# A change to a kernel

A Trainium2 kernel in raw Bass. Each change is traced through the code before it is run; then its result is given, and at the end why.

## The inputs

From the reference program:

~~~python
kernel_name = 'mk_gps_d2_gnn_r16_9e2c30'
~~~

The reference program's inputs, by name, type and shape:

~~~text
x: float32 [3125, 256]
src: int32 [100000]
dst: int32 [100000]
L0_gnn_Wq: float32 [2, 256, 256]
L0_gnn_Wk: float32 [2, 256, 256]
L0_gnn_Wv: float32 [2, 256, 256]
L0_gnn_Wo: float32 [2, 256, 256]
L0_gnn_ln_g: float32 [2, 256]
L0_gnn_ln_b: float32 [2, 256]
L0_gnn_w1: float32 [256, 1024]
L0_gnn_b1: float32 [1024]
L0_gnn_w2: float32 [1024, 256]
L0_gnn_b2: float32 [256]
L0_mix_w_qkv: float32 [768, 256, 5]
L0_mix_bn_gamma: float32 [768]
L0_mix_bn_beta: float32 [768]
L0_mix_w_dw: float32 [768, 1, 5]
L0_mix_w_pw: float32 [768, 32, 1]
L0_mix_w_res: float32 [256, 512, 1]
L0_mix_b_res: float32 [256]
L0_ffn_attention_mask: float32 [8, 1, 1, 256]
L0_ffn_wr: float32 [256, 1]
L0_ffn_br: float32 [1]
L0_ffn_w1: float32 [256, 1024]
L0_ffn_b1: float32 [1024]
L0_ffn_w2: float32 [1024, 256]
L0_ffn_b2: float32 [256]
L1_gnn_W: float32 [256, 256]
L1_mix_Wq: float32 [4, 256, 256]
L1_mix_Wk: float32 [4, 256, 256]
L1_mix_Wv: float32 [4, 256, 256]
L1_mix_Wo: float32 [4, 256, 256]
L1_mix_bo: float32 [4, 256]
L1_mix_ln1_g: float32 [4, 256]
L1_mix_ln1_b: float32 [4, 256]
L1_mix_W1: float32 [4, 256, 1024]
L1_mix_b1: float32 [4, 1024]
L1_mix_W2: float32 [4, 1024, 256]
L1_mix_b2: float32 [4, 256]
L1_mix_ln2_g: float32 [4, 256]
L1_mix_ln2_b: float32 [4, 256]
L1_ffn_W_gat: float32 [256, 16]
L1_ffn_att_src: float32 [4, 4]
L1_ffn_att_dst: float32 [4, 4]
L1_ffn_b_gat: float32 [16]
L1_ffn_ln_gamma: float32 [16]
L1_ffn_ln_beta: float32 [16]
L1_ffn_W1: float32 [4, 256, 512]
L1_ffn_b1: float32 [4, 512]
L1_ffn_W2: float32 [4, 512, 256]
L1_ffn_b2: float32 [4, 256]
L1_ffn_edge_index: int32 [2, 65536]
~~~

## The kernel

This version passes the check below. Parts that the changes do not touch are left out, as marked.

~~~python
from contextlib import ExitStack, contextmanager
import math
import numpy as np
import concourse.bass as bass
from concourse import mybir
F32 = mybir.dt.float32
I32 = mybir.dt.int32
BF16 = mybir.dt.bfloat16
ALU = mybir.AluOpType
ACT = mybir.ActivationFunctionType
AX = mybir.AxisListType.X
N, D, E = 3125, 256, 100000
P = 125
NT = N // P
ET = E // P
NV = 832
HEADS, DK = 8, 32
ROW = 2 * D
WIDE = HEADS * (DK + 1) + 1
GG = 4
GROUPS = NV // GG
BIG = 1.0e30
SLOTS = 4
TAIL = 112
EC = 65536 // 128
LOWS, HIGHS, WINDOWS, LAST = 64, 49, 25, 3135
TILES, CHUNKS, PAD = 544, 32, 4095 << 12
# ... lines 28 to 34 stand in the diff
ATANH_MAX = 0.5 * math.log((1.0 + MAXNORM) / (1.0 - MAXNORM))
class Names:
    pass
class Fetch:
    def __init__(self, nc, name):
        self.sem, self.due = nc.alloc_semaphore("fetched_" + name), 0
    def start(self, eng, pairs):
        for dst, dram in pairs:
# ... lines 43 to 46 left out
def fetching(*sets):
    def side(block, s):
        @block.sync
        def _(sp):
            for fetch, pairs in sets:
                fetch.start(sp, pairs)
    return side
def together(*sides):
    def side(block, s):
        for one in sides:
            one(block, s)
    return side
COUNT = [0]
@contextmanager
def phase(nc, g, *names):
    COUNT[0] += 1
    sems = [nc.alloc_semaphore(f"{n}_{COUNT[0]}") for n in names]
    with nc.Block() as block:
        yield block, dict(zip(names, sems))
    nc.clear_and_free_semaphores(sems)
    nc.all_engine_barrier()
# ... lines 68 to 74 left out
def before(eng, sem, t, unit=1, more=0, light=False):
# ... lines 76 to 80 left out
class Steps:
    def __init__(self, eng, sem, t=None, per=0):
        self.eng, self.sem, self.t, self.per, self.n = eng, sem, t, per, 0
    def __call__(self, ins):
        self.n += 1
        ins.then_inc(self.sem, 1)
        hold(self.eng, self.sem, self.n if self.t is None else self.t * self.per + self.n)
    def end(self):
        assert self.t is None or self.n == self.per, (self.n, self.per)
# ... lines 90 to 107 left out
    def sb(name, shape, dt=F32):
# ... lines 109 to 114 left out
    g.ident = sb("ident", [128, 128])
# ... lines 116 to 120 left out
    g.cat = sb("cat", [128, 2 * MIX + 64])
# ... lines 122 to 125 left out
    g.stat = sb("stat", [P, 8 * NT])
# ... lines 127 to 129 left out
    g.places = view(38400, E2 // 128).bitcast(I32)
# ... lines 131 to 137 left out
    g.h1 = sb("h1", [128, 2 * MIX])
# ... lines 139 to 141 left out
    g.ps = ctx.enter_context(nc.psum_tensor("ps", [128, 8, 512], F32))
# ... lines 143 to 145 left out
    g.mlp_w, g.proj_w, g.out_w, g.conv_w, g.small_a, g.small_b = (
        Fetch(nc, n) for n in ("mlp", "proj", "out", "conv", "small_a", "small_b"))
    g.h_back = [nc.alloc_semaphore(f"h_back{n}") for n in range(5)]
    g.proj = view(36608, 1536)
    return g
def constants(nc, g):
    with phase(nc, g, "made", "filled", "step") as (block, s):
# ... lines 153 to 159 left out
        def _(pool):
            nc.gpsimd.iota(it, [[1, 128]], base=0, channel_multiplier=0).then_inc(s["made"], 1)
            nc.gpsimd.iota(lane_i, [[1, 1]], base=0, channel_multiplier=1).then_inc(s["made"], 1)
            nc.gpsimd.memset(g.ident[:, :], 0.0).then_inc(s["made"], 1)
            nc.gpsimd.memset(g.ones[:, :], 1.0).then_inc(s["made"], 1)
            nc.gpsimd.memset(g.unit[:, :], 1.0).then_inc(s["made"], 1)
            nc.gpsimd.memset(g.eps[:, :], 1e-5).then_inc(s["made"], 1)
            nc.gpsimd.memset(g.ones_b, 1.0).then_inc(s["made"], 1)
            pool.wait_ge(s["made"], 7)
            nc.gpsimd.affine_select(out=g.ident[:, :], in_=g.ident[:, :], compare_op=ALU.not_equal, fill=1.0,
                                    base=0, pattern=[[-1, 128]], channel_multiplier=1).then_inc(s["filled"], 1)
        @block.vector
        def _(dve):
            V = nc.vector
            step = Steps(dve, s["step"])
            dve.wait_ge(s["made"], 7)
# ... lines 176 to 187 left out
def plan_visits(nc, g, src, dst, d, x, low, first_weights):
# ... lines 189 to 225 left out
    with phase(nc, g, "loaded", "iotas", "step", "key_ready", "key_stored", "key_back", "tau_ready", "gathered",
# ... lines 227 to 241 left out
        def _(sp):
# ... lines 243 to 258 left out
            sp.wait_ge(s["made"], 1)
# ... lines 260 to 283 left out
        def _(dve):
            step = Steps(dve, s["step"])
# ... lines 286 to 329 left out
            V.scalar_tensor_tensor(inn, df, 1.0, inn, ALU.add, ALU.mult).then_inc(s["made"], 1)
# ... lines 331 to 373 left out
def layernorm(nc, g, x, out, gamma=None, beta=None, side=None, counted=False):
    O3 = None if out is None else out.rearrange("p (t n) -> p t n", t=NT)
    mean, var, rstd, shift = (g.stat[:, k * NT:(k + 1) * NT] for k in range(4))
# ... lines 377 to 380 left out
    with phase(nc, g, "step", "counted", "var_ready", "std_ready", "ready", "scaled", "loaded", "side_a", "side_b") as (block, s):
# ... lines 382 to 385 left out
            def _(sp):
                sp.dma_start(g.o[:, 0:D], gamma.partition_broadcast(P)).then_inc(s["loaded"], 16)
                sp.dma_start(g.o[:, D:2 * D], beta.partition_broadcast(P)).then_inc(s["loaded"], 16)
        @block.vector
        def _(dve):
            step = Steps(dve, s["step"])
# ... lines 392 to 405 left out
            V.scalar_tensor_tensor(shift, mean, -1.0, rstd, ALU.mult, ALU.mult).then_inc(s["ready"], 1)
# ... lines 407 to 409 left out
            if gamma is not None:
                dve.wait_ge(s["loaded"], 32)
                for n in range(NT // 5):
                    five = O3[:, 5 * n:5 * n + 5, :]
# ... lines 414 to 423 left out
        def _(act):
# ... lines 425 to 429 left out
            with act.Fori(0, (NT - half) // 5) as i:
                for n in range(5):
                    t = i * 5 + (half + n)
                    nc.scalar.activation(col(out, t, D), col(x, t, D), ACT.Identity, bias=col(shift, t),
                                         scale=col(rstd, t)).then_inc(s["scaled"], 1)
# ... lines 435 to 440 left out
def tile_pass(nc, g, src, nk, outs, loads, finish, scale=None, shift=None, affine=None, hidden=None, bias=False, tables=None,
# ... lines 442 to 449 left out
    h1 = g.h1[:, 0:8 * P].rearrange("p (j r) -> p j r", r=P)
    def up(j):
# ... lines 452 to 494 left out
                act.sem_inc(s["taken"], 2)
# ... lines 496 to 609 left out
                split_bias(nc, g, Steps(dve, s["step"])).then_inc(s["bias"], 2)
# ... lines 611 to 615 left out
    V, (hi, rest, mid) = nc.vector, g.bias_parts
# ... lines 617 to 624 left out
def pair_pass(nc, g, src, H, func, finish, ready, scale=None, shift=None, affine=None, side=None, weave=None,
# ... lines 626 to 632 left out
    h1 = [g.h1[:, j * wide:(j + 1) * wide] if j < 6 else g.cat[:, 1024 + (j - 6) * wide:1024 + (j - 5) * wide] for j in range(nj)]
    def up(j):
# ... lines 635 to 645 left out
    with phase(nc, g, "staged", "turned", "fetched", "up", "act", "down", "kept", "side_a", "side_b", "step", "bias") as (block, s):
# ... lines 647 to 673 left out
        def _(pe):
            places = Places(weave.sum_pair if weave else None)
# ... lines 676 to 712 left out
        def _(dve):
            places = Places(weave.add_pair if weave else None)
# ... lines 715 to 728 left out
            split_bias(nc, g, Steps(dve, s["step"])).then_inc(s["bias"], 1)
# ... lines 730 to 741 left out
class Scatter:
    BATCH = 8
    def __init__(self, nc, rows, places, values):
        self.nc, self.rows, self.places, self.values = nc, rows.rearrange("(n o) -> n o", o=1), places, values
        self.landed = [nc.alloc_semaphore(f"placed{n}_{COUNT[0]}") for n in range(2)]
        self.given = self.base = 0
    def take(self, count):
        first, self.given = self.given, self.given + count
        assert self.given <= EC, self.given
        return first
    def send(self, pool, first, count):
        B = self.BATCH
        for c in range(first, first + count):
            n = c // B
            if c % B == 0 and n >= 2:
                pool.wait_ge(self.landed[n % 2], 16 * B * (n // 2))
            self.nc.gpsimd.indirect_dma_start(self.rows, bass.IndirectOffsetOnAxis(self.places[:, c - self.base:c - self.base + 1], 0),
                                              self.values[:, c - self.base:c - self.base + 1], None).then_inc(self.landed[n % 2], 16)
# ... lines 760 to 767 left out
            def _(sp):
                self.saved.start(sp, [(self.dram[:, n, :], ap[:, EC - TAIL:EC]) for n, ap in enumerate((self.places, self.values))])
        return side
    def bring_back(self, sp, at):
        self.base, self.places, self.values = EC - TAIL, at[:, 0:TAIL].bitcast(I32), at[:, TAIL:2 * TAIL].bitcast(I32)
        self.again.start(sp, [(ap, self.dram[:, n, :]) for n, ap in enumerate((self.places, self.values))])
    def beside(self, count):
        first = self.take(count)
        def side(block, s):
            @block.gpsimd
            def _(pool):
                self.send(pool, first, count)
        return side
# ... lines 781 to 788 left out
    def along(self, count, progress, marks):
        first = self.take(count)
        def side(block, s):
            @block.gpsimd
            def _(pool):
                self.send_along(pool, first, count, s[progress], marks)
        return side
# ... lines 796 to 806 left out
        self.marks = [g.view(at + (3 + n) * EC, EC) for n in range(2)]
# ... lines 808 to 810 left out
        self.count, self.first, self.through = (g.view(at + 128 + 64 * n, 64) for n in range(3))
# ... lines 812 to 819 left out
    def counted(self, V, sem, first=0, last=None):
# ... lines 821 to 830 left out
        first = self.first[:, 0:n]
# ... lines 832 to 913 left out
class RankByHigh(Ranking):
# ... lines 915 to 921 left out
            def _(sp):
                scatter.all_landed(sp)
                sp.dma_start(self.packed, d.by_low.rearrange("(p c) -> p c", p=128)).then_inc(s["loaded"], 16)
            @block.gpsimd
            def _(pool):
                self.triangle(pool, s["tri"])
            @block.vector
            def _(dve):
                V = nc.vector
                step = Steps(dve, s["step"])
                dve.wait_ge(s["loaded"], 16)
                step(V.tensor_scalar(high_i, self.packed, 18, None, ALU.logical_shift_right))
                step(V.tensor_copy(self.key, high_i))
# ... lines 935 to 948 left out
    def add_pair(self, t, place):
        V, q = self.nc.vector, 3 * t + place
# ... lines 951 to 955 left out
        n, places = q - 29, 44
# ... lines 957 to 969 left out
def add_into(ps, dst, coef, width=D):
# ... lines 971 to 975 left out
def split_k(dram, nk):
    return dram.rearrange("(k p) n -> p k n", k=nk)
def w3(buf, nk, n):
    return buf[:, 0:nk * n].rearrange("p (k n) -> p k n", k=nk)
def copy_into(ps, dst, rows=None):
# ... lines 981 to 1004 left out
def mix(nc, g, xn, x, w_qkv, gamma, beta, w_dw, w_pw, w_res, b_res, scatter, next_weights):
# ... lines 1006 to 1013 left out
        def _(act):
            nc.scalar.activation(g.b2, xn, ACT.Square).then_inc(s["squared"], 1)
            act.wait_ge(s["summed"], 1)
            nc.scalar.activation(nq, n2, ACT.Sqrt).then_inc(s["rooted"], 1)
            act.wait_ge(s["ready"], 1)
            nc.scalar.activation(za, n2, ACT.Ln, bias=1.0, scale=1.0)
            nc.scalar.activation(zb, n2, ACT.Ln, bias=1.0, scale=-1.0).then_inc(s["logged"], 1)
# ... lines 1021 to 1023 left out
            step = Steps(dve, s["step"])
# ... lines 1025 to 1029 left out
            V.tensor_scalar(n2, nq, MAXNORM, None, ALU.min).then_inc(s["ready"], 1)
# ... lines 1031 to 1042 left out
        def _(act):
            act.sem_inc(s["staged"], 1)
            with act.Fori(0, NT) as t:
                before(act, s["turned"], t)
                nc.scalar.activation(g.stage[:, 0:D], col(xn, t, D), ACT.Copy, scale=col(s1, t)).then_inc(s["staged"], 1)
# ... lines 1048 to 1050 left out
            pe.sem_inc(s["made"], 1)
# ... lines 1052 to 1066 left out
        def _(dve):
            dve.sem_inc(s["fetched"], 1)
            dve.sem_inc(s["kept"], 1)
            with dve.Fori(0, NT) as t:
                this(dve, s["turned"], t)
                before(dve, s["made"], t)
                nc.vector.tensor_copy(hT, psT).then_inc(s["fetched"], 1)
                this(dve, s["made"], t)
                nc.vector.tensor_copy(H3[:, 0:4, bass.ds(t * P, P)], psA)
                nc.vector.tensor_copy(H3[:, 4:6, bass.ds(t * P, P)], psB).then_inc(s["kept"], 1)
# ... lines 1077 to 1083 left out
        def _(sp):
            for a, b in ((gb, gamma), (bb, beta), (dw, w_dw[2])):
                sp.dma_start(a, b.rearrange("(j p) -> p j", p=128), allow_slow_non_contiguous=True).then_inc(s["loaded"], 16)
            sp.dma_start(brw, b_res.partition_broadcast(P)).then_inc(s["loaded"], 16)
            sp.dma_start(w3(g.w2, 4, D), split_k(w_res, 4)).then_inc(s["loaded"], 16)
            sp.wait_ge(s["zeroed"], 1)
            for q in range(4):
                sp.dma_start(BD[32 * q:32 * q + 32, :, 32 * q:32 * q + 32], w_pw[q]).then_inc(s["placed"], 16)
# ... lines 1092 to 1108 left out
            step = Steps(dve, s["step"])
# ... lines 1110 to 1121 left out
            V.tensor_tensor(sh, bb, sh, ALU.subtract).then_inc(s["ready"], 1)
# ... lines 1123 to 1126 left out
    with ExitStack() as ctx:
        small = g.cat[0:P, 2 * MIX:2 * MIX + 64]
        cat = [g.cat[0:P, 0:2 * MIX], g.h1[0:P, :]]
# ... lines 1130 to 1136 left out
        with phase(nc, g, "taken", "turned", "sq1", "nn1", "sq2", "nn2", "cat_ready", "sq3", "nn3", "out_ready",
# ... lines 1138 to 1182 left out
            def _(act):
                for q in (s["sq1"], s["nn1"], s["sq2"], s["nn2"], s["sq3"], s["nn3"], s["ofetched"], s["taken"]):
                    act.sem_inc(q, 1)
                def take(t, u):
                    two_before(act, s["turned"], t)
                    nc.scalar.copy(hjT[u], H3[:, :, bass.ds(t * P, P)]).then_inc(s["taken"], 1)
# ... lines 1189 to 1270 left out
        def _(act):
            nc.scalar.activation(sq, FT, ACT.Square).then_inc(s["squared"], 1)
            act.wait_ge(s["summed"], 1)
            nc.scalar.activation(nq, n2, ACT.Sqrt).then_inc(s["rooted"], 1)
            act.wait_ge(s["rooted"], 1)
            nc.scalar.activation(za, nq, ACT.Tanh).then_inc(s["tanhed"], 1)
# ... lines 1277 to 1279 left out
            step = Steps(dve, s["step"])
# ... lines 1281 to 1292 left out
        def _(dve):
            program(nc.vector, Steps(dve, s["step"]))
def graph_attention_layer(nc, g, d, Wo, gam, bet, upcoming, scatter, first):
    ps = [[g.ps[0:P, 2 + m + 3 * u, 0:D] for u in range(2)] for m in range(3)]
    wts = [g.w1[:, 0:512], g.w1[:, 512:1024], g.w1[:, 1024:1536]]
    rows = [g.h1[0:P, u * ROW:(u + 1) * ROW] for u in range(2)]
    rest = [g.o[:, u * D:(u + 1) * D] for u in range(2)]
    marks = {}
# ... lines 1301 to 1320 left out
        step = Steps(V, marks["cut"], t, 3)
# ... lines 1322 to 1330 left out
    tile_pass(nc, g, g.h, 2, [(mm_weights(wts[m], D), ps[m]) for m in range(3)], [], split, tables=[(d.kv, rows)], side=side,
              ready=[g.proj_w], also=keep_rows)
# ... lines 1333 to 1338 left out
        def _(sp):
            g.out_w.start(sp, [(w3(g.h1, 2, D), split_k(Wo, 2))])
            if first:
                scatter.bring_back(sp, g.w2)
            for n, back in enumerate(g.h_back):
                sp.dma_start(g.h[:, n * 5 * D:(n + 1) * 5 * D], d.h_kept[:, n * 5 * D:(n + 1) * 5 * D]).then_inc(back, 16)
            for fetch, pairs in upcoming:
                fetch.start(sp, pairs)
        if first:
            @block.scalar
            def _(act):
                act.wait_ge(s["counted"], 1)
                nc.scalar.activation(g.coef[:, 2 * NT:3 * NT], g.coef[:, NT:2 * NT], ACT.Sqrt).then_inc(s["rooted"], 1)
# ... lines 1352 to 1354 left out
            step = Steps(dve, s["step"])
# ... lines 1356 to 1368 left out
        def _(pool):
            nc.gpsimd.dma_start(g.x, d.x_kept).then_inc(s["side_b"], 16)
            pool.wait_ge(s["side_b"], 16)
    down = [g.ps[0:P, 4 + u, 0:D] for u in range(2)]
    add = add_into(down, g.h, g.unit)
# ... lines 1374 to 1381 left out
            def _(pool):
                scatter.again.wait(pool)
                scatter.send(pool, at, count)
# ... lines 1385 to 1388 left out
def edge_attention(nc, g, d):
# ... lines 1390 to 1404 left out
    cat = g.cat
# ... lines 1406 to 1409 left out
    spread = cat[0:HEADS, 1191:1227]
# ... lines 1411 to 1428 left out
    with phase(nc, g, "set", "chain", "one_hot", "picked", "multiplied", "reduced", "turned", "x_kept", "ended", "crossed",
# ... lines 1430 to 1435 left out
        def _(pool):
            for k in range(GROUPS):
                if k >= RG:
                    pool.wait_ge(s["weighed"], k - RG + 1)
                for j in range(GG):
                    v = k * GG + j
                    nc.gpsimd.indirect_dma_start(ring[k % RG][:, j, :], None, d.kv,
                                                 bass.IndirectOffsetOnAxis(g.srcv[:, v:v + 1], 0)).then_inc(got[k % RG], 16)
# ... lines 1444 to 1458 left out
        def _(dve):
# ... lines 1460 to 1489 left out
            def hot(k):
# ... lines 1491 to 1493 left out
                V.tensor_tensor(oh[k % 2].rearrange("p (j n) -> p j n", j=GG), g.iota[0:P, 0:P].unsqueeze(1).to_broadcast(wide),
                                g.relv[:, k * GG:(k + 1) * GG].unsqueeze(2).to_broadcast(wide), ALU.is_equal).then_inc(s["hot"], 1)
            def weigh(k):
# ... lines 1497 to 1501 left out
                V.tensor_tensor(heads(ms[k % 2])[:, :, :, 0:DK],
                                ring[k % RG][:, :, D:ROW].rearrange("p j (h c) -> p j h c", c=DK),
                                a.unsqueeze(3).to_broadcast([P, GG, HEADS, DK]), ALU.mult).then_inc(s["weighed"], 1)
            def local_ends(b):
# ... lines 1506 to 1510 left out
                V.tensor_tensor(ends, local[:, P - 1:P + 1].unsqueeze(2).to_broadcast([128, 2, VB]),
                                g.own_visit.unsqueeze(1).to_broadcast([128, 2, VB]), ALU.mult).then_inc(s["ended"], 1)
            def carry(b):
# ... lines 1514 to 1523 left out
                V.tensor_scalar(drops, g.ident[0:HEADS, 0:HEADS], drop, None, ALU.mult).then_inc(s["carried"], 1)
            def shift(b):
# ... lines 1526 to 1532 left out
                V.tensor_tensor(low, xT, top, ALU.subtract).then_inc(s["shifted"], 1)
            def rescale(b):
# ... lines 1535 to 1539 left out
                if b:
                    dve.wait_ge(s["zeroed"], b * VB)
                bank = flat[0:P, bass.ds(at[0], WIDE - 1)].rearrange("p (h c) -> p h c", c=DK + 1)
                V.tensor_tensor(bank, bank, factor.unsqueeze(2).to_broadcast([P, HEADS, DK + 1]), ALU.mult).then_inc(s["rescaled"], 1)
# ... lines 1544 to 1566 left out
        def _(pe):
# ... lines 1568 to 1586 left out
            def turn(b):
# ... lines 1588 to 1590 left out
                nc.tensor.transpose(psX, score[b % 2], g.ident[0:P, 0:P]).then_inc(s["turned"], 1)
# ... lines 1592 to 1594 left out
            def select(b):
                pe.wait_ge(s["carried"], b + 1)
                nc.tensor.matmul(psS, g.head_own, spread, start=True, stop=True).then_inc(s["selected"], 1)
            def turn_back(b):
                pe.wait_ge(s["shifted"], b + 1)
                nc.tensor.transpose(psA, low, g.ident[:, :]).then_inc(s["turned_back"], 1)
            def factor_row(b):
                pe.wait_ge(s["carried"], b + 1)
                pe.wait_ge(s["shifted"], b + 1)
                nc.tensor.matmul(psF, g.ones[0:HEADS, 0:P], drops, start=True, stop=True).then_inc(s["f_made"], 1)
            def add_up(k):
# ... lines 1606 to 1613 left out
                for j in range(GG):
                    if k * GG + j >= 2:
                        pe.wait_ge(s["zeroed"], k * GG + j - 1)
                    nc.tensor.matmul(flat[0:P, bass.ds(at[j], WIDE)], oh[k % 2][:, j * P:(j + 1) * P], ms[k % 2][:, j, :], start=False,
                                     stop=True, skip_group_check=True).then_inc(s["summed"], 1)
# ... lines 1619 to 1635 left out
        def _(act):
# ... lines 1637 to 1642 left out
            def factors(b):
# ... lines 1644 to 1647 left out
                nc.scalar.activation(factor, psF, ACT.Exp, scale=first_row).then_inc(s["factors"], 1)
            def weights(b):
# ... lines 1650 to 1652 left out
                nc.scalar.activation(weight, psA, ACT.Exp, scale=SCALE).then_inc(s["weights"], 1)
                if b >= 2:
                    act.wait_ge(s["z_kept"], SG * (b - 1))
                nc.scalar.activation(weight_z[b % 2], psA, ACT.Exp, scale=SCALE).then_inc(s["weights_z"], 1)
            def evict(k):
# ... lines 1658 to 1666 left out
                for j in range(GG):
# ... lines 1668 to 1670 left out
                    nc.scalar.copy(flat[0:P, bass.ds(clean[j], WIDE)], zeros[:, 0:WIDE]).then_inc(s["zeroed"], 1)
                    nc.scalar.copy(g.sums_all[:, bass.ds(home[j], WIDE)], flat[0:P, bass.ds(bank[j], WIDE)]).then_inc(s["evicted"], 1)
            def keep_z(k):
# ... lines 1674 to 1678 left out
                nc.scalar.copy(heads(ms[k % 2])[:, :, :, DK], a).then_inc(s["z_kept"], 1)
# ... lines 1680 to 1695 left out
def routed_ffn(nc, g, a, d, scatter):
    xn, x = g.h, g.x
    layernorm(nc, g, x, xn, side=together(scatter.beside(12), fetching(
        (g.mlp_w, big_weights(g, a["L0_ffn_w1"], a["L0_ffn_w2"])), (g.small_b, small_weights(g, a["L0_ffn_b1"], a["L0_ffn_b2"])))))
# ... lines 1700 to 1704 left out
    def take(n):
        at[0] += n
        return g.view(at[0] - n, n, P)
# ... lines 1708 to 1713 left out
    marks, through, zeros, tri = take(2 * NT), take(NT), take(NT), take(P)
    products, X3 = (b.rearrange("p (t n) -> p t n", t=NT) for b in (g.b2, xn))
    with phase(nc, g, "loaded", "step", "tri", "counted", "summed", "marked", "placed") as (block, s):
        @block.gpsimd
        def _(pool):
            nc.gpsimd.affine_select(out=tri, in_=g.ones[0:P, 0:P], compare_op=ALU.is_gt, fill=0.0, base=0, pattern=[[1, P]],
                                    channel_multiplier=-1).then_inc(s["tri"], 1)
        scatter.beside(40)(block, s)
        @block.sync
        def _(sp):
            sp.dma_start(wr, a["L0_ffn_wr"].rearrange("n o -> (n o)").partition_broadcast(P)).then_inc(s["loaded"], 16)
            sp.dma_start(br, a["L0_ffn_br"].partition_broadcast(P)).then_inc(s["loaded"], 16)
        @block.tensor
        def _(pe):
            for n in range(8):
                pe.wait_ge(s["counted"], n + 1)
                nc.tensor.matmul(g.ps[0:P, n % 2, 0:16], g.ones[0:P, 0:P], count, start=True, stop=True).then_inc(s["summed"], 1)
            pe.wait_ge(s["marked"], 1)
            pe.wait_ge(s["tri"], 1)
            nc.tensor.matmul(g.ps[0:P, 2, 0:2 * NT], g.ones[0:P, 0:P], marks, start=True, stop=True)
            nc.tensor.matmul(g.ps[0:P, 3, 0:NT], tri, marks[:, NT:2 * NT], start=True, stop=True).then_inc(s["placed"], 1)
        @block.vector
        def _(dve):
            V = nc.vector
            step = Steps(dve, s["step"])
# ... lines 1739 to 1754 left out
            def search(key, at, first, n0):
                step(V.memset(at, first))
                for n, size in enumerate((4096.0, 256.0, 16.0, 1.0)):
# ... lines 1758 to 1760 left out
                    V.tensor_reduce(count, cmp, AX, ALU.add).then_inc(s["counted"], 1)
# ... lines 1762 to 1771 left out
            V.tensor_scalar(marks[:, 0:NT], low, base[:, 1:2], None, ALU.is_gt)
            V.tensor_scalar(marks[:, NT:2 * NT], low, base[:, 1:2], None, ALU.is_equal).then_inc(s["marked"], 1)
            dve.wait_ge(s["placed"], 1)
            step(V.tensor_reduce(less, g.ps[0:P, 2, 0:NT], AX, ALU.add))
            step(V.tensor_copy(above, g.ps[0:P, 2, NT:2 * NT]))
            step(V.tensor_tensor_scan(through, above, zeros, 0.0, ALU.add, ALU.max))
            step(V.tensor_tensor(through, through, above, ALU.subtract))
            step(V.scalar_tensor_tensor(through, through, less, g.ps[0:P, 3, 0:NT], ALU.add, ALU.add))
            step(V.scalar_tensor_tensor(below, through, float(K1), marks[:, NT:2 * NT], ALU.is_lt, ALU.mult))
            step(V.tensor_tensor(below, below, marks[:, 0:NT], ALU.add))
# ... lines 1782 to 1788 stand in the diff
def mixer_out(g, a, l):
    return [(w3(g.cat[:, 1024:1536], 2, D), split_k(a["L1_mix_Wo"][l], 2))]
def mixer_small(g, a, l):
    return per_row(g, a["L1_mix_ln1_g"][l], a["L1_mix_ln1_b"][l]) + [(g.brow[:, :], a["L1_mix_bo"][l].partition_broadcast(3))]
def before_layer(g, a, l):
    return fetching((g.small_a, mixer_small(g, a, l)), (g.out_w, mixer_out(g, a, l)),
                    (g.mlp_w, big_weights(g, a["L1_mix_W1"][l], a["L1_mix_W2"][l])))
def graph_convolution(nc, g, a, d, scatter):
    layernorm(nc, g, g.x, g.h, side=together(scatter.beside(12), before_layer(g, a, 0)))
    ps = [g.ps[0:P, 4 + u, 0:D] for u in range(2)]
# ... lines 1799 to 1811 stand in the diff
        step = Steps(V, marks["cut"], t, 3)
        step(V.tensor_scalar(hi, ps[u], col(g.dinv, t), None, ALU.mult))
        step(V.scalar_tensor_tensor(rest[u], ps[u], col(g.dinv, t), hi, ALU.mult, ALU.subtract))
        step(V.tensor_copy(mid, rest[u]))
        step.end()
        return V.tensor_tensor(lo, rest[u], mid, ALU.subtract)
    tile_pass(nc, g, g.h, 2, [(mm_weights(g.cat, D), ps)], [], to_table, ready=[g.conv_w],
              tables=[(d.pieces, pieces)], side=side)
    return Convolution(nc, g, d, scatter)
class Convolution:
    RG = 3
    def __init__(self, nc, g, d, scatter):
        self.nc, self.g, self.d, self.scatter = nc, g, d, scatter
        self.acc = g.x
        W = 3 * D
        self.rows = [g.view(32000 + n * W // 2, W // 2, P).bitcast(BF16) for n in range(self.RG * GG)]
        self.oh = [g.cat[0:P, 256 * n:256 * n + 250].bitcast(BF16) for n in range(2)]
        self.bank = [g.ps[0:P, 6 + n, :] for n in range(2)]
# ... lines 1830 to 1834 left out
        def _(dve):
            self.nc.vector.memset(self.acc, 0.0)
            self.one_hots(0)
            self.one_hots(1)
    def one_hots(self, k):
        g, wide = self.g, [P, GG, P]
        self.nc.vector.tensor_tensor(self.oh[k % 2].rearrange("p (j n) -> p j n", j=GG),
                                     g.iota[0:P, 0:P].unsqueeze(1).to_broadcast(wide),
                                     g.relv[:, k * GG:(k + 1) * GG].unsqueeze(2).to_broadcast(wide), ALU.is_equal).then_inc(self.hot, 1)
    def beside(self, pairs, places=0, last=False, behind=0):
# ... lines 1845 to 1847 left out
        first, end = self.fetched, max(self.fetched, min(GROUPS, self.planned // 2 + self.RG - behind))
# ... lines 1849 to 1871 left out
    def woven(self, each, more=()):
        pairs = (NT + 1) // 2 if each == 0 else each * NT
        return Woven(self, self.planned - pairs - len(more), each, more)
# ... lines 1875 to 1879 left out
            def _(sp):
                self.scatter.all_landed(sp)
            @block.vector
            def _(dve):
                V = nc.vector
                step = Steps(dve, s["step"])
                A3 = self.acc.rearrange("p (t n) -> p t n", t=NT)
                dve.wait_ge(self.added, NV)
                step(V.tensor_tensor(A3, A3, g.dinv[:, :].unsqueeze(2).to_broadcast([P, NT, D]), ALU.mult))
                step(V.tensor_tensor(self.acc, self.acc, y, ALU.add))
                dve.wait_ge(self.back, 16)
                step(V.tensor_tensor(g.x, self.acc, old, ALU.add))
# ... lines 1892 to 1895 left out
        self.conv, self.each, self.more = conv, each, more
# ... lines 1897 to 1927 left out
        _, home = nc.values_load_multi_w_load_instructions(
            g.act_steer[:, k * 2 * GG + GG + 2 * (q % 2):k * 2 * GG + GG + 2 * (q % 2) + 2], engines=[dve.engine], min_val=0,
            max_val=(NT - 1) * D, skip_runtime_bounds_check_because="a window clamped below NT, times 256")
# ... lines 1931 to 1937 left out
            c.one_hots(k + 2)
def linear_attention(nc, g, a, d, l, conv):
    y = g.h
    q, k, v = g.b2, g.b3, g.b4
    side = conv.beside(0, places=2, behind=2 if l else 0)
    layernorm(nc, g, y, None, side=together(side, before_layer(g, a, l)) if l else side, counted=l > 0)
    ps = [[g.ps[0:P, 2 + 2 * u + m // 2, (m % 2) * D:(m % 2 + 1) * D] for u in range(2)] for m in range(3)]
# ... lines 1945 to 2019 stand in the diff
                                     skip_group_check=True)
                    nc.tensor.matmul(g.ps[:, 4 + c, 0:128], g.ones[0:P, :], kt, start=False, stop=False, skip_group_check=True)
            for c in range(2):
                nc.tensor.matmul(g.ps[:, 2 + c, 0:128], z, z, start=False, stop=True, skip_group_check=True)
                ins = nc.tensor.matmul(g.ps[:, 4 + c, 0:128], z, z, start=False, stop=True, skip_group_check=True)
            ins.then_inc(s["made"], 1)
            pe.wait_ge(s["ready"], 1)
            g.out_w.wait(pe)
            for c in range(2):
                ins = nc.tensor.matmul(g.ps[:, c, 0:D], ctxT[:, c, :], wo[:, c * D:(c + 1) * D], start=True, stop=True)
            ins.then_inc(s["fused"], 1)
        @block.vector
# ... lines 2032 to 2050 stand in the diff
def transformer(nc, g, a, d, conv):
    y = g.h
    for l in range(4):
        linear_attention(nc, g, a, d, l, conv)
        layernorm(nc, g, y, None, side=together(conv.beside(0, places=2, behind=2), fetching(
            (g.small_b, small_weights(g, a["L1_mix_b1"][l], a["L1_mix_b2"][l]) + per_row(g, a["L1_mix_ln2_g"][l], a["L1_mix_ln2_b"][l])))),
                  counted=True)
        upcoming = (g.proj_w, mixer_proj(g, a, l + 1)) if l < 3 else (
            g.conv_w, [(w3(g.cat[:, 1536:1568], 2, 16), split_k(a["L1_ffn_W_gat"], 2))])
        side = together(conv.beside(2 * NT + len(MORE), places=INMLP, last=l == 3, behind=2 if l < 3 else 0), fetching(upcoming))
        mlp(nc, g, y, 1024, ACT.Gelu, y, g.unit, ready=[g.mlp_w, g.small_b], affine=(g.vec[:, 32:34], g.vec[:, 34:36]),
            scale=g.stat[:, 2 * NT:3 * NT], shift=g.stat[:, 3 * NT:4 * NT], side=side,
            weave=conv.woven(2, MORE), stats=y if l < 3 else None)
# ... lines 2064 to 2074 left out
        self.rows = g.view(25760, TILES * 24).rearrange("p (t c) -> p t c", c=24)
# ... lines 2076 to 2101 left out
            def _(pool):
                nc.gpsimd.memset(seq_i[0:HEADS4, 0:1], 0)
                nc.gpsimd.memset(blk[:, 512:640], PAD).then_inc(s["blank"], 1)
# ... lines 2105 to 2126 left out
                step = Steps(dve, s["step"])
# ... lines 2128 to 2173 left out
class Lookup:
# ... lines 2175 to 2181 left out
        self.bank = [g.ps[:, 6 + n, 0:self.B * HEADS4] for n in range(2)]
# ... lines 2183 to 2205 left out
    def beside(self, e, stores):
# ... lines 2207 to 2221 left out
                def _(sp):
                    while self.fed < self.feeds_of(e):
                        self.feed(sp)
# ... lines 2225 to 2239 left out
        V, q = self.nc.vector, self.place["DVE"]
# ... lines 2241 to 2252 left out
        pe, first = nc.tensor, 2 * (q - self.LAG)
# ... lines 2254 to 2261 left out
        _, at = nc.values_load_multi_w_load_instructions(
            self.edges.at_look[:, first:first + 2], engines=[pe.engine], min_val=0, max_val=(WINDOWS - 1) * HEADS4,
            skip_runtime_bounds_check_because="a window clamped below WINDOWS, times 4")
# ... lines 2265 to 2274 left out
def edge_weights(nc, g, look):
# ... lines 2276 to 2284 left out
    ends, init, rows = g.ht[:, 0:2], g.ht[:, 4:5], g.h1[0:1, 0:512]
    psR, psC = g.ps[0:1, 6, 0:256], g.ps[:, 7, 0:1]
    with phase(nc, g, "ordered", "turned", "step", "put", "rowed", "carried", "turned_back") as (block, s):
# ... lines 2288 to 2290 left out
            step = Steps(dve, s["step"])
# ... lines 2292 to 2320 left out
        def _(pe):
# ... lines 2322 to 2325 left out
            for n in range(2):
                pe.wait_ge(s["put"], n + 1)
                nc.tensor.transpose(psR[:, 0:128], ends[:, 0:1], g.ident[:, :])
                nc.tensor.transpose(psR[:, 128:256], ends[:, 1:2], g.ident[:, :]).then_inc(s["rowed"], 1)
# ... lines 2330 to 2333 left out
    with phase(nc, g, "turned", "step", "shifted", "expd") as (block, s):
        @block.tensor
        def _(pe):
            for k in range(CS):
                ins = nc.tensor.transpose(flat[:, k * 128:(k + 1) * 128], own[:, k * 128:(k + 1) * 128], g.ident[:, :])
            ins.then_inc(s["turned"], 1)
        @block.vector
        def _(dve):
            V = nc.vector
            step = Steps(dve, s["step"])
# ... lines 2344 to 2355 left out
            V.tensor_tensor(t3, z, t3, ALU.subtract).then_inc(s["shifted"], 1)
# ... lines 2357 to 2363 left out
        def _(act):
            act.wait_ge(s["shifted"], 1)
            nc.scalar.activation(E.rows[:, :, 16:20], fwd.rearrange("p (t h) -> p t h", h=HEADS4), ACT.Exp).then_inc(s["expd"], 1)
            act.wait_ge(s["expd"], 1)
# ... lines 2368 to 2380 left out
        def _(act):
            for k in range(NC):
                rows = E.rows[:, k * CH:(k + 1) * CH, :]
                if k >= 2:
                    act.wait_ge(s["summed"], k - 1)
                nc.scalar.copy(pieces[k % 2][:, :, 0, :], rows).then_inc(s["high"], 1)
                act.wait_ge(s["rest"], k + 1)
                nc.scalar.copy(pieces[k % 2][:, :, 1, :], rows).then_inc(s["mid"], 1)
# ... lines 2389 to 2449 left out
        both = work[:, 200:400]
# ... lines 2451 to 2454 left out
            step = Steps(dve, s["step"])
# ... lines 2456 to 2476 left out
        def _(act):
            act.wait_ge(s["shifted"], 1)
            nc.scalar.activation(both, both, ACT.Exp).then_inc(s["expd"], 1)
            act.wait_ge(s["expd"], 1)
    return mine
def experts(nc, g, a, d, out):
    H, EX = HEADS4, EX4
# ... lines 2484 to 2494 left out
    layernorm(nc, g, x, xn, side=weights_of(0))
# ... lines 2496 to 2499 left out
    ps = [g.ps[0:P, 4 + u, 0:16] for u in range(2)]
# ... lines 2501 to 2504 left out
        def _(pool):
            nc.gpsimd.dma_start(d.x_kept, x).then_inc(s["side_b"], 16)
            pool.wait_ge(s["side_b"], 16)
# ... lines 2508 to 2532 left out
            step = Steps(dve, s["step"])
# ... lines 2534 to 2553 left out
    for e in range(EX):
        beside = together(weights_of(e + 1), look.beside(e, homes[e] is None)) if e + 1 < EX else look.beside(e, False)
# ... lines 2556 to 2566 left out
    def take(n):
        at[0] += n
        return g.view(at[0] - n, n, P)
# ... lines 2570 to 2575 left out
        def _(sp):
            for n, b in enumerate((a["L1_ffn_b_gat"], a["L1_ffn_ln_gamma"], a["L1_ffn_ln_beta"])):
                sp.dma_start(par[:, 16 * n:16 * n + 16], b.partition_broadcast(P)).then_inc(s["loaded"], 16)
        @block.gpsimd
        def _(pool):
            nc.gpsimd.memset(lower, 0.0).then_inc(s["lowset"], 1)
            pool.wait_ge(s["lowset"], 1)
            for n in range(1, EX):
                nc.gpsimd.memset(lower[:, n * EX:n * EX + n], 1.0).then_inc(s["lowset"], 1)
        @block.scalar
        def _(act):
            act.wait_ge(s["var"], 1)
            nc.scalar.activation(q1, v1, ACT.Sqrt, bias=g.eps[0:P, :], scale=1.0 / 16).then_inc(s["std"], 1)
            act.wait_ge(s["shifted"], 1)
            nc.scalar.activation(ex, scr, ACT.Exp).then_inc(s["expd"], 1)
# ... lines 2591 to 2593 left out
            step = Steps(dve, s["step"])
# ... lines 2595 to 2642 left out
        def _(sp):
            for n in range(NT // TS):
                sp.wait_ge(s["mixed"], EX * TS * (n + 1))
                sp.dma_start(out[n * TS * P:(n + 1) * TS * P, :].rearrange("(t p) n -> p t n", p=P),
                             total[:, n * TS * D:(n + 1) * TS * D].rearrange("p (t n) -> p t n", t=TS)).then_inc(s["written"], 16)
            sp.wait_ge(s["written"], 16 * (NT // TS))
# ... lines 2649 to 2663 left out
    def dram(name, shape, dt=F32):
        return nc.dram_tensor(name, shape, dt, kind="Internal").ap()
# ... lines 2666 to 2681 left out
        layernorm(nc, g, g.x, g.h, side=together(by_low.beside(12), by_low.keep_tail(d.tail)))
# ... lines 2683 to 2692 left out
        mlp(nc, g, g.h, 1024, ACT.Relu, g.x, g.unit, ready=[g.mlp_w, g.small_b], weave=rank)
# ... lines 2694 to 2728 left out
~~~

## The check

Each version is built for the chip and then run in the instruction-level simulator with its race detector on. The run must end, and the outputs must be finite and agree with the reference within bounds. A version can fail by a data race, a semaphore race, a deadlock, NaN or inf, wrong values, a read of memory that it has not written, or a refusal by the build. The simulator fills memory that was never written with NaN and refuses most reads of bytes that still belong to an earlier tile.

## Change 1, to the kernel above

~~~diff
--- before.py
+++ after.py
@@ -28,7 +28,7 @@
 FILLED = 537
 HEADS4, EX4 = 4, 4
 MORE = tuple(t for t in range(NT) if t % 3 != 1)[:16]
-INQKV, SOFT, CTX, INOUT, INMLP = 9, 18, 18, 10, 18
+INQKV, SOFT, INOUT, INMLP = 9, 24, 10, 20
 MIX = 768
 E2 = 65536
 MAXNORM = float(np.float32(1.0) - np.float32(1e-5))
@@ -1782,7 +1782,7 @@
             step(V.tensor_tensor(g.coef[:, 0:NT], below, wt, ALU.mult))
             step(V.tensor_tensor(x, x, xn, ALU.add))
     mlp(nc, g, xn, 1024, ACT.Gelu_apprx_tanh, x, g.coef[:, 0:NT], ready=[g.mlp_w, g.small_b],
-        side=together(scatter.along(130, "up", range(0, 4 * (NT + 1) // 2)), fetching((g.conv_w, [(w3(g.cat[:, 0:512], 2, D), split_k(a["L1_gnn_W"], 2))]),
+        side=together(scatter.along(140, "up", range(0, 4 * (NT + 1) // 2)), fetching((g.conv_w, [(w3(g.cat[:, 0:512], 2, D), split_k(a["L1_gnn_W"], 2))]),
                                                     (g.proj_w, mixer_proj(g, a, 0)))))
 def mixer_proj(g, a, l):
     return proj_weights(g.proj, [a["L1_mix_" + w][l] for w in ("Wq", "Wk", "Wv")])
@@ -1799,13 +1799,13 @@
     pieces = [g.o[:, u * 384:(u + 1) * 384].bitcast(BF16) for u in range(2)]
     rest = [g.h1[0:P, u * D:(u + 1) * D] for u in range(2)]
     marks = {}
-    first = scatter.take(10)
+    first = scatter.take(40)
     def side(block, s):
         marks["cut"] = s["side_a"]
         @block.gpsimd
         def _(pool):
             nc.gpsimd.dma_start(d.x_kept, g.x).then_inc(s["side_b"], 16)
-            scatter.send(pool, first, 10)
+            scatter.send(pool, first, 40)
             pool.wait_ge(s["side_b"], 16)
     def to_table(V, t, u):
         hi, mid, lo = (pieces[u][:, n * D:(n + 1) * D] for n in range(3))
@@ -1945,75 +1945,60 @@
     wts = [g.proj[:, 512 * n:512 * (n + 1)] for n in range(3)]
     aff = (g.vec[:, 32:34], g.vec[:, 34:36])
     both = g.view(12800, 2 * NT * D, P).rearrange("p (m t n) -> p m t n", m=2, t=NT)
+    kcol, marks = g.o[:, 0:D], {}
+    def k_row(t):
+        return k[:, t * D:(t + 1) * D]
     def keep(V, t, u):
+        if t:
+            V.wait_ge(marks["taken"], t + 2)
+        if t == 1:
+            V.tensor_copy(kcol, k_row(0)).then_inc(marks["peak"], 1)
+        elif t:
+            V.wait_ge(marks["peak"], t - 1)
+            V.tensor_tensor(kcol, kcol, k_row(t - 1), ALU.max).then_inc(marks["peak"], 1)
         return V.tensor_copy(col(v, t, D), ps[2][u])
+    def peaks(block, s):
+        marks["peak"], marks["taken"] = s["side_a"], s["taken"]
     def keep_both(S, t, u):
         return S.copy(both[:, :, t, :], couple[u])
     couple = [g.ps[0:P, 2 + 2 * u, 0:2 * D].rearrange("p (m n) -> p m n", m=2) for u in range(2)]
     two = g.proj[:, 0:1024].rearrange("p (m k n) -> p k m n", m=2, k=2)
     tile_pass(nc, g, y, 2, [(lambda c: two[:, c], couple), (mm_weights(wts[2], D), ps[2])], [], keep, affine=aff,
-              scale=g.stat[:, 2 * NT:3 * NT], shift=g.stat[:, 3 * NT:4 * NT], side=conv.beside(NT, places=INQKV, behind=2), weave=conv.woven(1),
+              scale=g.stat[:, 2 * NT:3 * NT], shift=g.stat[:, 3 * NT:4 * NT], side=together(peaks, conv.beside(NT, places=INQKV, behind=2)), weave=conv.woven(1),
               ready=[g.proj_w, g.small_a], also=keep_both)
     S = float(DK) ** -0.25
     Q4 = q.rearrange("p (n d) -> p n d", d=DK)
     K3 = k.rearrange("p (t n) -> p t n", t=NT)
-    KT = k.rearrange("p (t n) -> p n t", t=NT)
     qm = g.ht[0:P, 0:NT * HEADS]
-    kcol = g.o[:, 0:D]
     kmT = g.vec[:, 0:2]
     bd = g.h1[:, 0:256].rearrange("p (k n) -> p k n", k=2)
-    with phase(nc, g, "step", "kcol", "kturn", "kmax", "krow", "ksub", "qsub", "kexp", "qexp") as (block, s):
+    ctxT = g.h1[:, 640:896].rearrange("p (c n) -> p c n", c=2)
+    rk = g.h1[:, 256:512].rearrange("p (c n) -> p c n", c=2)
+    wctx, wo = g.proj[:, 0:512], g.cat[:, 1024:1536]
+    hd = g.h1[:, 512:640]
+    FIVES = NT // 5
+    halves = ((0, 13), (13, NT))
+    with phase(nc, g, "kcol", "kturn", "kmax", "krow", "ksub", "kexp", "qsub", "qexp", "zeroed", "masked", "step", "made", "ready",
+               "fused") as (block, s):
         conv.beside(0, places=SOFT)(block, s)
-        @block.vector
-        def _(dve):
-            V = nc.vector
-            step = Steps(dve, s["step"])
-            V.tensor_reduce(kcol, KT, AX, ALU.max).then_inc(s["kcol"], 1)
-            step(V.tensor_reduce(qm, Q4, AX, ALU.max))
-            V.tensor_tensor(Q4, Q4, qm.unsqueeze(2).to_broadcast([P, NT * HEADS, DK]), ALU.subtract).then_inc(s["qsub"], 1)
-            dve.wait_ge(s["kturn"], 1)
-            step(V.tensor_reduce(kmT, g.ps[:, 0, 0:2 * P].rearrange("p (k r) -> p k r", r=P), AX, ALU.max))
-            for c in range(2):
-                ins = V.tensor_scalar(bd[:, c, :], g.ident[:, :], kmT[:, c:c + 1], None, ALU.mult)
-            ins.then_inc(s["kmax"], 1)
-            dve.wait_ge(s["krow"], 1)
-            step(V.tensor_copy(kcol, g.ps[0:P, 1, 0:D]))
-            V.tensor_tensor(K3, K3, kcol.unsqueeze(1).to_broadcast([P, NT, D]), ALU.subtract).then_inc(s["ksub"], 1)
-            dve.wait_ge(s["qexp"], 1)
-            step(V.tensor_reduce(qm, Q4, AX, ALU.add))
-            step(V.reciprocal(qm, qm))
-            step(V.tensor_tensor(Q4, Q4, qm.unsqueeze(2).to_broadcast([P, NT * HEADS, DK]), ALU.mult))
         @block.tensor
         def _(pe):
             pe.wait_ge(s["kcol"], 1)
             for c in range(2):
                 ins = nc.tensor.transpose(g.ps[:, 0, c * P:(c + 1) * P], kcol[:, c * 128:(c + 1) * 128], g.ident[0:P, 0:P])
             ins.then_inc(s["kturn"], 1)
+            pe.wait_ge(s["zeroed"], 1)
+            z = g.o[0:1, 256:384]
+            for c in range(2):
+                nc.tensor.matmul(g.ps[:, 2 + c, 0:128], z, z, start=True, stop=False, skip_group_check=True)
+                nc.tensor.matmul(g.ps[:, 4 + c, 0:128], z, z, start=True, stop=False, skip_group_check=True)
             pe.wait_ge(s["kmax"], 1)
             for c in range(2):
                 ins = nc.tensor.matmul(g.ps[0:P, 1, c * 128:(c + 1) * 128], g.ones[:, 0:P], bd[:, c, :], start=True, stop=True)
             ins.then_inc(s["krow"], 1)
-        @block.scalar
-        def _(act):
-            act.wait_ge(s["qsub"], 1)
-            nc.scalar.activation(q, q, ACT.Exp, scale=S).then_inc(s["qexp"], 1)
-            act.wait_ge(s["ksub"], 1)
-            nc.scalar.activation(k, k, ACT.Exp, scale=S).then_inc(s["kexp"], 1)
-            act.wait_ge(s["kexp"], 1)
-    ctxT = g.h1[:, 0:256].rearrange("p (c n) -> p c n", c=2)
-    rk = g.h1[:, 256:512].rearrange("p (c n) -> p c n", c=2)
-    wctx, wo = g.proj[:, 0:512], g.cat[:, 1024:1536]
-    hd = g.h1[:, 512:640]
-    with phase(nc, g, "masked", "zeroed", "made", "step", "ready", "fused") as (block, s):
-        conv.beside(0, places=CTX)(block, s)
-        @block.tensor
-        def _(pe):
-            pe.wait_ge(s["zeroed"], 1)
-            z = g.o[0:1, 0:128]
-            for c in range(2):
-                nc.tensor.matmul(g.ps[:, 2 + c, 0:128], z, z, start=True, stop=False, skip_group_check=True)
-                nc.tensor.matmul(g.ps[:, 4 + c, 0:128], z, z, start=True, stop=False, skip_group_check=True)
             for t in range(NT):
+                if t % 5 == 0:
+                    pe.wait_ge(s["kexp"], t // 5 + 1)
                 for c in range(2):
                     kt = k[:, t * D + c * 128:t * D + (c + 1) * 128]
                     nc.tensor.matmul(g.ps[:, 2 + c, 0:128], v[:, t * D + c * 128:t * D + (c + 1) * 128], kt, start=False, stop=False,
@@ -2032,19 +2017,56 @@
         def _(dve):
             V = nc.vector
             step = Steps(dve, s["step"])
-            V.memset(g.o[0:1, 0:128], 0.0).then_inc(s["zeroed"], 1)
+            V.tensor_tensor(kcol, kcol, k_row(NT - 1), ALU.max).then_inc(s["kcol"], 1)
+            V.memset(g.o[0:1, 256:384], 0.0).then_inc(s["zeroed"], 1)
             V.memset(hd, 0.0).then_inc(s["masked"], 1)
+            dve.wait_ge(s["kturn"], 1)
+            step(V.tensor_reduce(kmT, g.ps[:, 0, 0:2 * P].rearrange("p (k r) -> p k r", r=P), AX, ALU.max))
+            for c in range(2):
+                ins = V.tensor_scalar(bd[:, c, :], g.ident[:, :], kmT[:, c:c + 1], None, ALU.mult)
+            ins.then_inc(s["kmax"], 1)
             dve.wait_ge(s["masked"], 1)
             for b in range(4):
                 V.memset(hd[32 * b:32 * b + 32, 32 * b:32 * b + 32], 1.0).then_inc(s["masked"], 1)
+            dve.wait_ge(s["krow"], 1)
+            for n in range(FIVES):
+                five = K3[:, 5 * n:5 * n + 5, :]
+                V.tensor_tensor(five, five, g.ps[0:P, 1, 0:D].unsqueeze(1).to_broadcast([P, 5, D]), ALU.subtract).then_inc(s["ksub"], 1)
+            def rows(a, b):
+                return Q4[:, a * HEADS:b * HEADS, :], qm[:, a * HEADS:b * HEADS]
+            def spread(m):
+                return m.unsqueeze(2).to_broadcast([P, m.shape[1], DK])
+            step(V.tensor_reduce(qm, Q4, AX, ALU.max))
+            for a, b in halves:
+                some, m = rows(a, b)
+                V.tensor_tensor(some, some, spread(m), ALU.subtract).then_inc(s["qsub"], 1)
+            dve.wait_ge(s["qsub"], 2)
+            for n, (a, b) in enumerate(halves):
+                some, m = rows(a, b)
+                dve.wait_ge(s["qexp"], n + 1)
+                step(V.tensor_reduce(m, some, AX, ALU.add))
+                step(V.reciprocal(m, m))
+                V.tensor_tensor(some, some, spread(m), ALU.mult)
             dve.wait_ge(s["masked"], 5)
             dve.wait_ge(s["made"], 1)
             step(V.reciprocal(rk, g.ps[:, 4:6, 0:128]))
             for c in range(2):
-                step(V.tensor_tensor(rk[:, c, :], rk[:, c, :], hd, ALU.mult))
+                ins = V.tensor_tensor(rk[:, c, :], rk[:, c, :], hd, ALU.mult)
+            step(ins)
             V.tensor_tensor(ctxT, g.ps[:, 2:4, 0:128], rk, ALU.mult).then_inc(s["ready"], 1)
             dve.wait_ge(s["fused"], 1)
             step(V.tensor_copy(wctx.rearrange("p (c n) -> p c n", c=2), g.ps[:, 0:2, 0:D]))
+        @block.scalar
+        def _(act):
+            for n in range(FIVES):
+                act.wait_ge(s["ksub"], n + 1)
+                five = k[:, 5 * n * D:5 * (n + 1) * D]
+                nc.scalar.activation(five, five, ACT.Exp, scale=S).then_inc(s["kexp"], 1)
+            for n, (a, b) in enumerate(halves):
+                act.wait_ge(s["qsub"], n + 1)
+                some = q[:, a * D:b * D]
+                nc.scalar.activation(some, some, ACT.Exp, scale=S).then_inc(s["qexp"], 1)
+            act.wait_ge(s["qexp"], 2)
     down = [g.ps[0:P, 4 + u, 0:D] for u in range(2)]
     tile_pass(nc, g, q, 2, [(mm_weights(wctx, D), down)], [], add_into(down, y, g.unit), bias=True, side=conv.beside((NT + 1) // 2, places=INOUT, behind=2),
               weave=conv.woven(0), ready=[g.small_a], stats=y)
~~~

### Trace

1. Hunks in order.
 - Constants: INQKV 9, SOFT 18→24, CTX removed, INOUT 10, INMLP 18→20.
 - routed_ffn: `scatter.along` count 130→140.
 - graph_convolution: `take(10)`/`send(...,10)` become 40.
 - linear_attention, QKV pass: `keep` now maintains a running maximum in `kcol` (g.o[:, 0:256]), using `side_a` and `taken`.
 - The softmax and context phases merge into one with 14 semaphores. `ctxT` moves to g.h1 640:896 and the zero row to g.o[0:1, 256:384]. K is handled in fives and Q in halves 0..13 and 13..25.

2. Do the scatter counts still cover every column?
 - Old, outside the layers: 12+40+130+12+10 = 204. Per layer: 2+9+18+18+10+2+18 = 77, times 4 = 308. The sum is 512.
 - New, outside: 12+40+140+12+40 = 244. Per layer: 2+9+24+10+2+20 = 67, times 4 = 268. The sum is 512 again.
 - `assert self.given <= EC` has EC = 65536//128 = 512, so nothing is lost and nothing overruns.

3. Do the new start points upset `send`?
 - It numbers batches by absolute column, `n = c // B`, and waits `16 * B * (n // 2)` when c % 8 == 0. Column 16 wants 128 on landed[0], which is columns 0..7. Column 192 has n=24 and wants 1536 on landed[0], the twelve even batches before it.
 - Phase boundaries play no part in this. The 140 columns over 52 marks are split by `send_along`, whose lines are left out. The old 130 was not a multiple of 52 either.
 - In graph_convolution the pool queue issues the x copy, 40 sends, then `wait_ge(s["side_b"], 16)`. The sends wait only on earlier sends.

4. Is removing one `conv.beside(0, ...)` a loss of fetches?
 - `end` depends on `self.planned // 2 + self.RG - behind`, and pairs=0 leaves `planned` alone. SOFT with behind=0 already reaches the same end that CTX would. The second call added only places, which step 2 accounts for.

5. Running maximum in `keep`. Is `t` a Python integer? `both[:, :, t, :]` indexes with plain t and the pass is woven, so the branches resolve at build.
 - t=0: only the v copy.
 - t=1: wait taken ≥ 3, copy row 0 into kcol, peak=1.
 - t=2: taken ≥ 4, peak ≥ 1, max with row 1, peak=2.
 - t=12: taken ≥ 14, peak ≥ 11, row 11.
 - t=24: taken ≥ 26, peak ≥ 23, row 23, peak=24.
 - The next phase takes row 24 after the barrier, so all 25 rows enter.

6. Does taken ≥ t+2 prove that row t-1 is in SBUF? The visible line is `act.sem_inc(s["taken"], 2)`. With one increment on each `keep_both`, taken is t+2 after tile t-1, which fits exactly. The line that attaches the increment is left out. The seed of 2 fits a count of releases for the two buffers of `couple`.
 - Each wait is for the previous tile's ScalarE copy, whose PSUM input was made before this tile's. No cycle shows in the printed lines.

7. The in-place max on kcol is a VectorE read-after-write. The Trainium skill's VectorE page says the pipeline drain does not make that safe without a semaphore. `V.wait_ge(marks["peak"], t - 1)` supplies it. Could `side_a` also be driven by conv? conv's visible increments use its own semaphores (`self.hot`). The remaining lines of `beside` are left out.
 - Is g.o free in that pass? graph_convolution's tile_pass keeps `pieces` in g.o, so the pass itself does not use it. Conv's rows are view(32000), its one-hots g.cat and its accumulator g.x.

8. Merged phase, opening. VectorE: max → kcol=1, memset z → zeroed=1, memset hd → masked=1, wait kturn. TensorE: after kcol, two transposes into bank 0, kturn=1, then the z matmuls into banks 2..5 after zeroed. VectorE reads bank 0 meanwhile, a different bank.
 - The reduce into kmT is stepped, bd is written, kmax=1. TensorE writes bank 1, krow=1. VectorE next touches bank 1 only after `dve.wait_ge(s["krow"], 1)`. The mask memsets wait masked ≥ 1 and bring it to 5.

9. K by fives. The subtraction has one SBUF input and one PSUM input, [P,1,256] broadcast to [P,5,256], with SBUF output. That is within the rule of at most one PSUM tensor. n=0 covers rows 0..4 and n=4 rows 20..24.
 - ScalarE waits ksub ≥ n+1, exponentiates columns 5nD..5(n+1)D, and kexp becomes n+1. TensorE at t=0 waits 1, at t=10 waits 3, at t=20 waits 5. The five groups match.
 - Bank 1 is still being read while TensorE accumulates in 2..5. TensorE writes banks 0 and 1 again only after `ready`, which VectorE issues after all its subtractions.

10. Q by halves. qm over 200 groups is stepped. Half 0 is groups 0..104 and columns 0..3328; half 1 is 104..200 and 3328..6400. qsub reaches 2, and VectorE waits for 2 before it overwrites m. ScalarE waits qsub ≥ n+1 and sets qexp n+1. VectorE then reduces (stepped), takes the reciprocal (stepped) and multiplies.
 - The multiply has no increment. Does its result escape? No later instruction in the phase reads q. Later stepped VectorE operations follow it in a strict FIFO queue before the phase ends.

11. Tail. `rk` for c=0 and c=1 writes disjoint halves, and `step(ins)` carries the second. In-order completion covers the first, as with the two bd writes under kmax. ctxT at 640:896 overlaps neither bd 0:256, rk 256:512 nor hd 512:640, and h1 has 1536 columns. z at 256:384 misses kcol, and TensorE last reads z before `made`.
 - For a cycle: VectorE waits kturn, krow, qexp, made, fused; TensorE waits kcol, zeroed, kmax, kexp, ready; ScalarE waits ksub, qsub. Each is raised earlier in its producer's order, so the chain drains.

12. Are zero regions intact? The Trainium skill's PSUM page says a first matmul clears bits over the whole bank. Banks 2..5 each get one `start=True`, then only accumulation. The transposes and krow use banks 0 and 1, so no partial sum is cut off.

13. Weighing. No fault follows from the printed lines, and the scatter total balances exactly. The riskiest new access is VectorE reading k_row(t-1), written by ScalarE in the same pass. `V.wait_ge(marks["taken"], t + 2)` closes it given the seed of 2. What remains is the unseen use of `taken`, `side_a` and g.o inside that pass. The forecast is a pass.

Verdict before the run: it passes the check (chance of passing: 83 in 100).

### Result

The version passed the check. It also gave the right result on a Trainium2 chip.

## Why change 1 passed

A near version failed with a data race:

~~~text
PsumBankConflict: PSUM bank conflict (core 0): Activation READ(ps) and the earlier DVE READ(ps) both use PSUM bank 2, partitions 0-31, and nothing orders them: the earlier instruction is DVE instruction #6275 and engine Activation is only synchronized with DVE instructions through #6272.
Prior Instruction I-128985 : DVE TensorCopy wait:S[down_27]>=2 out=[dt.float32@o_set:[[768, 125], [1, 256]]] in=[dt.float32@ps_set+1280:[[4096, 125], [1, 256]]]  update:S[side_a_27]++1
Current Instruction I-128423 : ACT TensorCopy wait:S[down_27]>=2 out=[dt.float32@arena_set+12800:[[39104, 125], [6400, 2], [1, 256]]] in=[dt.float32@ps_set+1024:[[4096, 125], [1, 512]]]  update:S[taken_27]++1
~~~

From that version to this one:

~~~diff
--- before.py
+++ after.py
@@ -1947,14 +1947,17 @@
     both = g.view(12800, 2 * NT * D, P).rearrange("p (m t n) -> p m t n", m=2, t=NT)
     kcol, marks = g.o[:, 0:D], {}
+    def k_row(t):
+        return k[:, t * D:(t + 1) * D]
     def keep(V, t, u):
-        fresh = couple[u][:, 1, :]
         if t:
-            V.wait_ge(marks["peak"], t)
-            V.tensor_tensor(kcol, kcol, fresh, ALU.max).then_inc(marks["peak"], 1)
-        else:
-            V.tensor_copy(kcol, fresh).then_inc(marks["peak"], 1)
+            V.wait_ge(marks["taken"], t + 2)
+        if t == 1:
+            V.tensor_copy(kcol, k_row(0)).then_inc(marks["peak"], 1)
+        elif t:
+            V.wait_ge(marks["peak"], t - 1)
+            V.tensor_tensor(kcol, kcol, k_row(t - 1), ALU.max).then_inc(marks["peak"], 1)
         return V.tensor_copy(col(v, t, D), ps[2][u])
     def peaks(block, s):
-        marks["peak"] = s["side_a"]
+        marks["peak"], marks["taken"] = s["side_a"], s["taken"]
     def keep_both(S, t, u):
         return S.copy(both[:, :, t, :], couple[u])
@@ -1976,9 +1979,10 @@
     FIVES = NT // 5
     halves = ((0, 13), (13, NT))
-    with phase(nc, g, "kturn", "kmax", "krow", "ksub", "kexp", "qsub", "qexp", "zeroed", "masked", "step", "made", "ready",
+    with phase(nc, g, "kcol", "kturn", "kmax", "krow", "ksub", "kexp", "qsub", "qexp", "zeroed", "masked", "step", "made", "ready",
                "fused") as (block, s):
         conv.beside(0, places=SOFT)(block, s)
         @block.tensor
         def _(pe):
+            pe.wait_ge(s["kcol"], 1)
             for c in range(2):
                 ins = nc.tensor.transpose(g.ps[:, 0, c * P:(c + 1) * P], kcol[:, c * 128:(c + 1) * 128], g.ident[0:P, 0:P])
@@ -2014,4 +2018,5 @@
             V = nc.vector
             step = Steps(dve, s["step"])
+            V.tensor_tensor(kcol, kcol, k_row(NT - 1), ALU.max).then_inc(s["kcol"], 1)
             V.memset(g.o[0:1, 256:384], 0.0).then_inc(s["zeroed"], 1)
             V.memset(hd, 0.0).then_inc(s["masked"], 1)
~~~

The likeliest place to break was the running maximum over K rows inside `keep`. ScalarE's `keep_both` reads `couple[u]`, the Q and K products in bank 2 or 4. VectorE's own `ps[2][u]` lies in bank 3 or 5. This version keeps VectorE off the couple bank: it reads the SBUF copy, `k_row(t - 1)`, after `V.wait_ge(marks["taken"], t + 2)`. `taken` starts at 2 and each ScalarE copy adds 1 (the message shows `update:S[taken_27]++1`), so t + 2 means tiles 0 to t-1 are copied.

The near version read `fresh = couple[u][:, 1, :]` in PSUM. The message names that pair: the DVE TensorCopy at `ps_set+1280`, and the ACT TensorCopy of 512 columns at `ps_set+1024`. At 512 columns a bank, both are in bank 2. Both wait only on `S[down_27]>=2`, which orders each after the matmul and neither after the other. The deciding rule is in the message and in the Trainium skill's PSUM page: two engines on one bank and quadrant must be ordered, even when both read and the columns differ.

`V.wait_ge(marks["peak"], t - 1)` orders the in-place maximum between VectorE instructions. The near version on the chip: not run.

The trace in hindsight. The forecast was right. Steps 5 to 7 decided it: the maximum follows one tile behind, reads SBUF, and is gated by `taken` and `peak`. Recounted: 244 + 4·67 = 512 scatter columns; seed 2 plus t copies gives t + 2; banks 2 to 5 get one `start=True` each. Step 6 rested on the left-out line that increments `taken`; the near version's message now shows it. Step 7 rested partly on left-out lines for `side_a` and g.o; the pass, and the clean chip result, settle them for this version. Step 3 left `send_along` unseen, and the same results settle that. The trace did not say that reading K from SBUF also keeps VectorE off bank 2 or 4, the hazard the near version met.

To carry over. When work is added to one engine's eviction step, check which PSUM bank its operand lies in and whether another engine evicts from that bank without an order between them; two reads of different columns still conflict. Reading the SBUF copy is sound only once it is ordered after the copying engine's completion for that tile, as by a wait that counts those completions or by the barrier between phases.
